# A change to a kernel

A Trainium2 kernel in raw Bass. Each change is traced through the code before it is run; then its result is given, and at the end why.

## The inputs

From the reference program:

~~~python
kernel_name = 'mk_xattn_ffn_d1_seqx_r8_160c64'
~~~

The reference program's inputs, by name, type and shape:

~~~text
x: float32 [4, 256, 256]
ctx_1024: float32 [4, 256, 128]
L0_xattn_Wq: float32 [128, 128]
L0_xattn_bq: float32 [128]
L0_xattn_Wk: float32 [128, 128]
L0_xattn_bk: float32 [128]
L0_ffn_gate_w: float32 [8, 256]
L0_ffn_w_gate: float32 [8, 128, 256]
L0_ffn_w_up: float32 [8, 128, 256]
L0_ffn_w_down: float32 [8, 256, 128]
L0_ffn_sh_gate: float32 [256, 256]
L0_ffn_sh_up: float32 [256, 256]
L0_ffn_sh_down: float32 [256, 256]
L0_ffn_se_gate_w: float32 [1, 256]
~~~

## The kernel

This version passes the check below. Parts that the changes do not touch are left out, as marked.

~~~python
from contextlib import ExitStack
import numpy as np
import concourse.bass as bass
from concourse import mybir
P = 128
B = 4
L = 256
D = 128
E = 8
LT = L // P
KT = L // P
NT = B * LT
HB = 2
N = HB * L
HALVES = B // HB
SH = 2
UNITS = E + SH
R = E + 2
# ... lines 19 to 25 stand in the diff
PAIRS = (BLOCKS + 1) // 2
JB = 2 * PAIRS
# ... lines 28 to 38 stand in the diff
ALU = mybir.AluOpType
ACT = mybir.ActivationFunctionType
AX = mybir.AxisListType
def xattn_moe_kernel(nc, proj, x, router, ffn, slots_dram, routed_dram, out):
    with ExitStack() as ctx:
        def sb(name, shape, dt=F32):
            return ctx.enter_context(nc.sbuf_tensor(name, shape, dt))
        def sem(name):
            return ctx.enter_context(nc.semaphore(name))
        bank = [ctx.enter_context(nc.psum_tensor(f"bank{i}", [P, 512], F32)) for i in range(8)]
# ... lines 49 to 58 stand in the diff
        iota8 = sb("iota8", [P, 2 * LT, E])
        before = sb("before", [P, P], BF16)
# ... lines 61 to 65 left out
        lane = sb("lane", [P, 1])
        qT = sb("qT", [P, B * L])
# ... lines 68 to 92 stand in the diff
        margin = sb("margin", [P, NT, 2])
        tanh_sb = sb("tanh_sb", [P, NT, 2])
# ... lines 95 to 99 left out
        tally = sb("tally", [P, B, LT + 1, E], BF16)
        sel = sb("sel", [P, LT, 2, E])
        slot = sb("slot", [P, NT, 2], I32)
        count = sb("count", [P, E + 1])
        pad_of = sb("pad_of", [P, E], I32)
        blocks_up = sb("blocks_up", [P, E], I32)
        blocks_of = sb("blocks_of", [P, E], I32)
# ... lines 107 to 111 left out
        row_of = sb("row_of", [P, JB], I32)
        expert_of = sb("expert_of", [P, JB], I32)
        left_step = sb("left_step", [P, E])
        left_terms = sb("left_terms", [P, JB, E])
        left = sb("left", [P, JB])
# ... lines 117 to 129 stand in the diff
        router_in = sem("router_in")
        ffn_in = [sem(f"ffn_in{u}") for u in range(UNITS)]
        xg_in = [sem(f"xg_in{i}") for i in range(NXG)]
# ... lines 133 to 147 stand in the diff
        pads_known, padded, zeros_ready = sem("pads_known"), sem("padded"), sem("zeros_ready")
# ... lines 149 to 174 stand in the diff
        E_BANK = [bank[4], bank[5], bank[1], bank[2]]
        PT_BANK = [bank[6], bank[3], bank[0], bank[7]]
        XM_BANK = [bank[4], bank[5], bank[1], bank[2]]
        XNT_BANK = [bank[6], bank[3], bank[0], bank[7]]
        SCORE_BANK, PREFIX_BANK = bank[4], bank[5]
        SH_GATE = [[bank[6], bank[1]], [bank[0], bank[1]]]
        SH_UP = [[bank[3], bank[2]], [bank[7], bank[2]]]
        SH_OUT = [[bank[6], bank[3]], [bank[0], bank[7]]]
        XG_BANK = [bank[6], bank[3]]
        GU_BANK = [bank[1], bank[2]]
        ACTT_BANK = [bank[4], bank[5]]
        Y_BANK = [bank[0], bank[7]]
# ... lines 187 to 193 stand in the diff
            return min(2, BLOCKS - 2 * p)
        def blocks_before(p):
# ... lines 196 to 198 left out
        def _(sp):
            for i, (c0, c1) in enumerate(((0, C0 + L), (C0 + L, C0 + N), (C0 + N, C0 + B * L))):
# ... lines 201 to 210 stand in the diff
            sp.wait_ge(pads_known, 1)
            for e in range(E):
                row = sp.value_load(pad_of[0:1, e:e + 1], min_val=e * EROWS, max_val=(e + 1) * EROWS - P)
                sp.dma_start(slots_dram[bass.ds(row, P), :], zeros[:]).then_inc(padded, 16)
            sp.wait_ge(table_ready, 1)
            sp.wait_ge(scattered, 16 * 2 * NT)
            sp.wait_ge(padded, 16 * (E + 1))
            for j in range(BLOCKS):
                if j >= NXG:
                    sp.wait_ge(xgT_ready, (j - NXG) // 2 + 1)
                    sp.wait_ge(place_ready, (j - NXG) // 2 + 1)
                row = sp.value_load(row_of[0:1, j:j + 1], min_val=0, max_val=(E + 1) * EROWS - P)
                sp.dma_start(xg[:, j % NXG, :], slots_dram[bass.ds(row, P), :]).then_inc(xg_in[j % NXG], 16)
            for i in range(NY):
                mine = [p for p in range(PAIRS) if p % NY == i]
                sp.wait_ge(y_sent[i], 16 * sum(blocks_in(p) for p in mine))
            for i in range(NT):
                sp.dma_start(back[:, i], routed_dram[i * 2 * P:(i + 1) * 2 * P, :].rearrange(
                    "(p a) n -> p a n", a=2)).then_inc(back_in[i], 16)
            for i in range(NT):
                sp.wait_ge(out_ready, i + 1)
                sp.dma_start(out[i], x1[:, i, :]).then_inc(out_stored, 16)
            sp.wait_ge(out_stored, 16 * NT)
        @block.gpsimd
        def _(pool):
            steps = [0]
            def then(ins):
# ... lines 238 to 253 stand in the diff
                for i in range(b * LT, (b + 1) * LT):
                    for a in range(2):
                        pool.indirect_dma_start(
                            out=slots_dram[:, :], out_offset=bass.IndirectOffsetOnAxis(ap=slot[:, i, a:a + 1], axis=0),
                            in_=rows[:, i, a, :], in_offset=None).then_inc(scattered, 16)
            def send_y(j):
# ... lines 260 to 262 left out
                pool.indirect_dma_start(
                    out=routed_dram[:, :], out_offset=bass.IndirectOffsetOnAxis(ap=place[:, j:j + 1], axis=0),
# ... lines 265 to 280 left out
            pool.iota(block_row[:], pattern=[[P, JB]], base=0, channel_multiplier=0,
# ... lines 282 to 306 stand in the diff
                send_y(j)
        @block.scalar
        def _(act):
            steps = [0]
            for b in range(B):
                tiles_b = slice(b * LT, (b + 1) * LT)
                act.dma_start(x_sb[:, tiles_b, :], x[tiles_b].rearrange("t p n -> p t n")).then_inc(x_in[b], 16)
            def store_qk(i):
                cols = slice(*CTX[i])
                act.wait_ge(qk_ready, 2 * i + 2)
                act.activation(qT[:, cols], Q_PS[i], ACT.Identity, bias=bq).then_inc(q_stored, 1)
                act.activation(kT[:, cols], K_PS[i], ACT.Identity, bias=bk).then_inc(k_stored, 1)
            def store_xT(b):
                act.wait_ge(xT_ready, b + 1)
                act.copy(xT[:, b], tiles(XT_BANK[b])).then_inc(xT_stored, 1)
            def load_table(func):
                act.activation(unread[:], unread_in[:], func)
            def exps(b):
                act.wait_ge(nmax_ready, b + 1)
                for t in range(LT):
                    i = b * LT + t
                    last = act.activation(pexp[:, b, t, :], tiles(E_BANK[b])[:, t, :], ACT.Exp,
                                          bias=nmax[:, i:i + 1], accum_out=psums[:, i:i + 1])
                last.then_inc(exp_ready, 1)
            def store_probT(b):
                act.wait_ge(probT_ready, b + 1)
# ... lines 333 to 350 stand in the diff
                act.activation(tanh_sb[:, half], margin[:, half], ACT.Tanh, scale=0.5).then_inc(tanh_ready, 1)
# ... lines 352 to 369 stand in the diff
                    act.wait_ge(r_act_ready, p - 1)
# ... lines 371 to 383 stand in the diff
                    mine = [q for q in range(p) if q % NY == p % NY]
                    act.wait_ge(y_sent[p % NY], 16 * sum(blocks_in(q) for q in mine))
                n = blocks_in(p)
                act.copy(y_sb[:, p % NY, 0:n, :], tiles(Y_BANK[p % 2])[:, 0:n, :]).then_inc(y_stored, 1)
# ... lines 388 to 390 left out
            store_xT(0)
            store_qk(1)
            exps(0)
# ... lines 394 to 442 stand in the diff
            steps = [0]
            def then(ins):
# ... lines 445 to 472 stand in the diff
                               negate=True).then_inc(nmax_ready, 1)
            def normalise(b):
                dve.wait_ge(exp_ready, b + 1)
                then(dve.reciprocal(rsum[:, b * LT:(b + 1) * LT], psums[:, b * LT:(b + 1) * LT]))
                for t in range(LT):
# ... lines 478 to 512 stand in the diff
                then(last)
                for i in range(b * LT, (b + 1) * LT):
                    last = dve.max_index(topi[:, i, :], top[:, i, :], score[:, i, 0:E])
                then(last)
                then(dve.tensor_tensor(picks[:, both], iota8[:].rearrange("p (t a) e -> p t a e", t=LT),
                                       topi[:, both, 0:2].rearrange("p t (a o) -> p t a o", o=1)
                                       .broadcast_to([P, LT, 2, E]), ALU.is_equal))
                dve.tensor_tensor(tally[:, b, 0:LT], picks[:, both, 0, :], picks[:, both, 1, :],
                                  ALU.add).then_inc(picked_ready, 1)
                dve.tensor_copy(margin[:, both, 1], score[:, both, E])
                dve.tensor_tensor(margin[:, both, 0], top[:, both, 0], top[:, both, 1],
                                  ALU.subtract).then_inc(margin_ready, 1)
# ... lines 525 to 528 left out
            def slots(b):
                both = slice(b * LT, (b + 1) * LT)
                dve.wait_ge(prefix_ready, b + 1)
                dve.tensor_tensor(sel[:], picks[:, both],
                                  prefix_of(b * LT, (b + 1) * LT).rearrange("p (t o e) -> p t o e", t=LT, o=1)
                                  .broadcast_to([P, LT, 2, E]), ALU.mult).then_inc(prefix_read, 1)
                dve.wait_ge(prefix_read, b + 1)
                with nc.allow_low_precision(reason="whole numbers"):
                    dve.tensor_reduce(slot[:, both], sel[:], AX.X, ALU.add).then_inc(slot_ready, 1)
# ... lines 538 to 541 left out
            def block_table():
# ... lines 543 to 554 left out
                dve.tensor_tensor(row_of[:], row_sum[:], block_row[:], ALU.add).then_inc(table_ready, 1)
            def block_ends():
                then(dve.tensor_tensor(left_step[:], count[:, 1:E + 1], count[:, 0:E], ALU.subtract))
                then(dve.scalar_tensor_tensor(left_step[:], blocks_of[:], float(P), left_step[:], ALU.mult, ALU.add))
                then(dve.tensor_tensor(left_terms[:], past[:], of_expert(left_step[:]), ALU.mult))
                then(dve.tensor_reduce(left[:], left_terms[:], AX.X, ALU.add))
                then(dve.scalar_tensor_tensor(left[:], left[:], count[:, 0:1], block_row[:], ALU.add, ALU.subtract))
                then(dve.tensor_scalar(valid[:], left[:], lane[:, 0:1], None, ALU.is_gt))
                then(dve.tensor_scalar(nowhere[:], valid[:], -float(PLACES), float(PLACES), ALU.mult, ALU.add))
            def shares(h):
                dve.wait_ge(tanh_ready, h + 1)
                half = slice(h * HB * LT, (h + 1) * HB * LT)
                dve.tensor_scalar(sgate[:, half], tanh_sb[:, half, 1], 0.5, 0.5, ALU.mult, ALU.add)
                dve.tensor_scalar(share0[:, half], tanh_sb[:, half, 0], 0.5, 0.5, ALU.mult, ALU.add)
                then(dve.tensor_scalar(share1[:, half], tanh_sb[:, half, 0], -0.5, 0.5, ALU.mult, ALU.add))
# ... lines 570 to 594 stand in the diff
                    last = dve.scalar_tensor_tensor(place[:, j:j + 1], xg[:, j % NXG, L:L + 1].bitcast(I32),
                                                    valid[:, j:j + 1], nowhere[:, j:j + 1], ALU.mult, ALU.add)
                last.then_inc(place_ready, 1)
            def routed_act(p):
                dve.wait_ge(r_silu_ready, p + 1)
                if p >= 2:
                    dve.wait_ge(actT_ready, p - 1)
# ... lines 602 to 613 stand in the diff
                                              ALU.mult, ALU.add))
                dve.scalar_tensor_tensor(x1[:, i, :], back[:, i, 1, :], share1[:, i:i + 1], x1[:, i, :],
                                         ALU.mult, ALU.add).then_inc(out_ready, 1)
# ... lines 617 to 623 left out
            moments1(2)
# ... lines 625 to 666 stand in the diff
            shares(0)
            base(0)
            block_ends()
# ... lines 670 to 688 stand in the diff
        def _(pe):
            def transpose4(dst, src):
                for k in range(KT):
# ... lines 692 to 699 left out
            def transpose_x(b):
# ... lines 701 to 703 left out
                transpose4(tiles(XT_BANK[b]), x_sb[:, b * LT:(b + 1) * LT, :]).then_inc(xT_ready, 1)
# ... lines 705 to 712 left out
            def transpose_prob(b):
                pe.wait_ge(prob_ready, b + 1)
                pe.wait_ge(xT_stored, (1, 2, 3, 4)[b])
                transpose4(tiles(PT_BANK[b]), pexp[:, b]).then_inc(probT_ready, 1)
            def attend(b):
                pe.wait_ge(xT_stored, b + 1)
                pe.wait_ge(probT_stored, b + 1)
                for t in range(LT):
                    for k in range(KT):
                        last = pe.matmul(tiles(XM_BANK[b])[:, t, :], xT[:, b, k, t * P:(t + 1) * P],
                                         probT[:, b % 2, k, :], start=(k == 0), stop=(k == KT - 1))
                last.then_inc(xm_ready, 1)
# ... lines 725 to 727 left out
            def transpose_xn(b):
                pe.wait_ge(xn_ready, b + 1)
# ... lines 730 to 747 stand in the diff
                pe.wait_ge(x1_ready, 2)
                pe.wait_ge(picked_ready, b + 1)
                if b:
                    pe.wait_ge(prefix_read, b)
                i0, i1, end = b * LT, b * LT + 1, (b + 1) * LT
                pe.matmul(prefix_of(i0, end), ones[:], tally[:, b, LT:, :].broadcast_to([P, LT, E]), start=True,
                          stop=False)
                pe.matmul(prefix_of(i1, end), ones[:], tally[:, b, 0, :], start=False, stop=False)
                last = pe.matmul(prefix_of(i0, end), before[:], tally[:, b, 0:LT, :], start=False, stop=True)
                if b == B - 1:
                    pe.matmul(prefix_of(NT, NT + 1), ones[:], no_region[:], start=True, stop=False)
                    for t in range(LT + 1):
                        pe.matmul(prefix_of(NT, NT + 1), ones[:], tally[:, b, t, :], start=False, stop=(t == LT))
                    for t in range(LT + 1):
                        last = pe.matmul(prefix_of(NT + 1, NT + 2), ones[:], tally[:, b, t, :], start=(t == 0),
# ... lines 763 to 779 stand in the diff
                    pe.wait_ge(sh_act_ready, 2)
                shared_hidden(h, u, 0, SH_GATE[h][u]).then_inc(sh_gate_ready, 1)
            def shared_up(h, u):
# ... lines 783 to 802 stand in the diff
                    pe.wait_ge(xg_in[j % NXG], 16 * (j // NXG + 1))
                    for k in range(KT):
# ... lines 805 to 832 stand in the diff
            def routed_down(p):
                if p < 2:
# ... lines 835 to 846 stand in the diff
            project(0)
# ... lines 848 to 861 left out
            attend(1)
# ... lines 863 to 892 stand in the diff
                routed_hidden(p)
                if p + 2 < PAIRS:
# ... lines 895 to 900 stand in the diff
           L0_ffn_w_up, L0_ffn_w_down, L0_ffn_sh_gate, L0_ffn_sh_up, L0_ffn_sh_down, L0_ffn_se_gate_w):
    import concourse.bacc as bacc
    from concourse.bass_utils import run_bass_kernel_spmd
    def rows(a):
        return np.asarray(a, dtype=np.float32)
    ctxT = rows(ctx_1024).reshape(B * L, D).T
    proj = np.concatenate([rows(L0_xattn_bq)[:, None], rows(L0_xattn_bk)[:, None], rows(L0_xattn_Wq).T,
                           rows(L0_xattn_Wk).T, ctxT], axis=1)
    router = np.concatenate([rows(L0_ffn_gate_w), rows(L0_ffn_se_gate_w), np.zeros((1, L), np.float32)], axis=0)
    router = router.T.reshape(KT, P, R).transpose(1, 0, 2)
# ... lines 911 to 917 left out
    ffn = np.concatenate([hidden, down.transpose(0, 2, 1)], axis=2)
# ... lines 919 to 928 left out
~~~

## The check

Each version is built for the chip and then run in the instruction-level simulator with its race detector on. The run must end, and the outputs must be finite and agree with the reference within bounds. A version can fail by a data race, a semaphore race, a deadlock, NaN or inf, wrong values, a read of memory that it has not written, or a refusal by the build. The simulator fills memory that was never written with NaN and refuses most reads of bytes that still belong to an earlier tile. The race detector takes semaphore waits and drains, with what follows from them, as order. Queue order serves between TensorE's matmuls and transposes, except in the row-tile case below; on another engine it does not order a compute instruction's write after an earlier compute instruction's read, whatever the distance. It also counts as data races, when nothing orders them, two engines on one PSUM bank and 32-partition quadrant, reads included; two matmuls from different row tiles of one tiling mode into one bank and quadrant; and two Pool instructions in which different Q7 cores both read or both write the same 16 partitions, the cores being counted from each operand's start partition. A wait on an engine's compute instruction covers its earlier compute instructions. Most reads of SBUF or PSUM bytes last written under another tensor's name are refused, padding included.

## Change 1, to the kernel above

~~~diff
--- before.py
+++ after.py
@@ -19,7 +19,6 @@
 WU = 3 * L
 EPS = 1e-5
 WARM = 7
-STAGES = 5
 EROWS = B * L + P
 ROW = L + 8
 BLOCKS = 2 * B * L // P + E - 1
@@ -28,11 +27,7 @@
 NXG = 6
 NY = 3
 PLACES = 2 * B * L
-RSQRT_SEED = float(0x5F1FFFF9)
-RSQRT_STEPS = 9
-RSQRT_A, RSQRT_B = 0.703952253, 2.38924456
 F32 = mybir.dt.float32
-F32R = mybir.dt.float32r
 BF16 = mybir.dt.bfloat16
 I32 = mybir.dt.int32
 U32 = mybir.dt.uint32
@@ -49,10 +44,7 @@
         proj_sb = sb("proj_sb", [P, 2 + 2 * D + B * L])
         x_sb = sb("x_sb", [P, NT, L])
         router_sb = sb("router_sb", [P, KT, R])
-        router_parts = sb("router_parts", [P, KT, 2, R], F32R)
-        ffn_sb = sb("ffn_sb", [P, STAGES, WU])
-        ffn_hi = sb("ffn_hi", [P, UNITS, WU], F32R)
-        ffn_lo = sb("ffn_lo", [P, UNITS, WU], F32R)
+        ffn_sb = sb("ffn_sb", [P, UNITS, WU])
         ident = sb("ident", [P, P])
         zeros = sb("zeros", [P, ROW])
         warm = sb("warm", [P, N], BF16)
@@ -68,25 +60,22 @@
         kT = sb("kT", [P, B * L])
         stats = sb("stats", [P, NT, 6])
         mv = sb("mv", [P, NT, 2])
-        veps = sb("veps", [P, NT])
-        seed = sb("seed", [P, NT], I32)
-        yy = sb("yy", [P, NT])
         rstd = sb("rstd", [P, NT])
         shift = sb("shift", [P, NT])
+        neg_half = sb("neg_half", [P, NT])
         xT = sb("xT", [P, B, KT, L])
         nmax = sb("nmax", [P, NT])
         psums = sb("psums", [P, NT])
         rsum = sb("rsum", [P, NT])
         pexp = sb("pexp", [P, B, LT, L])
         probT = sb("probT", [P, 2, KT, L])
-        xr = sb("xr", [P, NT, L])
         x1 = sb("x1", [P, NT, L])
         stats2 = sb("stats2", [P, NT, 6])
         mv2 = sb("mv2", [P, NT, 2])
         rstd2 = sb("rstd2", [P, NT])
+        shift2 = sb("shift2", [P, NT])
         rows = sb("rows", [P, NT, 2, ROW])
-        xnT_hi = sb("xnT_hi", [P, KT, B * L], F32R)
-        xnT_lo = sb("xnT_lo", [P, KT, B * L], F32R)
+        xnT = sb("xnT", [P, KT, B * L])
         score = sb("score", [P, NT, R])
         top = sb("top", [P, NT, 8])
         topi = sb("topi", [P, NT, 8], U32)
@@ -117,13 +106,13 @@
         valid = sb("valid", [P, JB])
         nowhere = sb("nowhere", [P, JB])
         place = sb("place", [P, JB], I32)
-        sh_hi = sb("sh_hi", [P, SH, N], F32R)
-        sh_lo = sb("sh_lo", [P, SH, N], F32R)
+        sh_silu = sb("sh_silu", [P, SH, N])
+        sh_act = sb("sh_act", [P, HALVES, SH, N])
         xg = sb("xg", [P, NXG, ROW])
-        xg_hi = sb("xg_hi", [P, 2, KT, 2, P], F32R)
-        xg_lo = sb("xg_lo", [P, 2, KT, 2, P], F32R)
-        r_hi = sb("r_hi", [P, 2, 2, P], F32R)
-        r_lo = sb("r_lo", [P, 2, 2, P], F32R)
+        xgT = sb("xgT", [P, 2, KT, 2, P])
+        r_silu = sb("r_silu", [P, 2, 2, P])
+        r_act = sb("r_act", [P, 2, 2, P])
+        r_actT = sb("r_actT", [P, 2, 2, P])
         y_sb = sb("y_sb", [P, NY, 2, L])
         proj_in = [sem("proj_in0"), sem("proj_in1"), sem("proj_in23")]
         x_in = [sem(f"x_in{b}") for b in range(B)]
@@ -133,15 +122,15 @@
         back_in = [sem(f"back_in{i}") for i in range(NT)]
         warm_ready, ident_ready, const_ready = sem("warm_ready"), sem("ident_ready"), sem("const_ready")
         pool_step, dve_step = sem("pool_step"), sem("dve_step")
-        router_split, ffn_hi_ready, ffn_split = sem("router_split"), sem("ffn_hi_ready"), sem("ffn_split")
         qk_ready, q_stored, k_stored = sem("qk_ready"), sem("q_stored"), sem("k_stored")
         xT_ready, xT_stored = sem("xT_ready"), sem("xT_stored")
-        shift_ready, xr_ready = sem("shift_ready"), sem("xr_ready")
+        moments_ready, rstd_ready = sem("moments_ready"), sem("rstd_ready")
+        moments2_ready, rstd2_ready, shift2_ready = sem("moments2_ready"), sem("rstd2_ready"), sem("shift2_ready")
         energy_ready, nmax_ready, exp_ready = sem("energy_ready"), sem("nmax_ready"), sem("exp_ready")
         prob_ready, probT_ready, probT_stored = sem("prob_ready"), sem("probT_ready"), sem("probT_stored")
-        xm_ready, x1_ready = sem("xm_ready"), sem("x1_ready")
+        xm_ready, x1_ready, x1_whole = sem("xm_ready"), sem("x1_ready"), sem("x1_whole")
         xn_ready, rows_ready = sem("xn_ready"), sem("rows_ready")
-        xnT_ready, xnT_hi_ready, xnT_lo_ready = sem("xnT_ready"), sem("xnT_hi_ready"), sem("xnT_lo_ready")
+        xnT_ready, xnT_stored = sem("xnT_ready"), sem("xnT_stored")
         score_ready, margin_ready, tanh_ready = sem("score_ready"), sem("margin_ready"), sem("tanh_ready")
         score_read, prefix_read = sem("score_read"), sem("prefix_read")
         picked_ready, prefix_ready, slot_ready = sem("picked_ready"), sem("prefix_ready"), sem("slot_ready")
@@ -149,26 +138,20 @@
         table_ready, scattered = sem("table_ready"), sem("scattered")
         sh_gate_ready, sh_up_ready = sem("sh_gate_ready"), sem("sh_up_ready")
         sh_silu_ready, sh_act_ready = sem("sh_silu_ready"), sem("sh_act_ready")
-        sh_hi_ready, sh_lo_ready = sem("sh_hi_ready"), sem("sh_lo_ready")
         sh_out_ready, base_ready = sem("sh_out_ready"), sem("base_ready")
-        xgT_ready, xg_hi_ready, xg_lo_ready = sem("xgT_ready"), sem("xg_hi_ready"), sem("xg_lo_ready")
+        xgT_ready, xgT_stored = sem("xgT_ready"), sem("xgT_stored")
         gu_ready, r_silu_ready, r_act_ready = sem("gu_ready"), sem("r_silu_ready"), sem("r_act_ready")
-        actT_ready, r_hi_ready, r_lo_ready = sem("actT_ready"), sem("r_hi_ready"), sem("r_lo_ready")
+        actT_ready, actT_stored = sem("actT_ready"), sem("actT_stored")
         y_ready, y_stored, place_ready = sem("y_ready"), sem("y_stored"), sem("place_ready")
         y_sent = [sem(f"y_sent{i}") for i in range(NY)]
         out_ready, out_stored = sem("out_ready"), sem("out_stored")
         back = rows[:, :, :, 0:L]
-        sh_silu = xT[:, 0:2].rearrange("p b k n -> p b (k n)")
-        sh_act = xT[:, 2:4].rearrange("p b k n -> p b (k n)")
-        r_silu = probT[:, 0].rearrange("p k (b n) -> p k b n", b=2)
-        r_act = probT[:, 1].rearrange("p k (b n) -> p k b n", b=2)
         bq, bk = proj_sb[:, 0:1], proj_sb[:, 1:2]
         wqT, wkT = proj_sb[:, 2:2 + D], proj_sb[:, 2 + D:2 + 2 * D]
         C0 = 2 + 2 * D
         ctxT = proj_sb[:, C0:C0 + B * L]
         CTX = [(0, L), (L, N), (N, B * L)]
         UNIT_ORDER = [E, E + 1] + list(range(E))
-        SPLIT_AT = {u: i for i, u in enumerate(UNIT_ORDER)}
         Q_PS = [bank[0][:, 0:L], bank[1][:, 0:L], bank[2][:, :]]
         K_PS = [bank[0][:, L:N], bank[1][:, L:N], bank[3][:, :]]
         XT_BANK = [bank[6], bank[7], bank[0], bank[7]]
@@ -187,7 +170,7 @@
         def tiles(ps):
             return ps[:, :].rearrange("p (t n) -> p t n", t=2)
         def scores_of(b):
-            return SCORE_BANK[:, b * LT * 2 * R:(b + 1) * LT * 2 * R]
+            return SCORE_BANK[:, b * LT * R:(b + 1) * LT * R].rearrange("p (t r) -> p t r", t=LT)
         def prefix_of(t0, t1):
             return PREFIX_BANK[:, t0 * E:t1 * E]
         def blocks_in(p):
@@ -201,10 +184,8 @@
                 if i == 2:
                     sp.dma_start(router_sb[:], router).then_inc(router_in, 16)
                 sp.dma_start(proj_sb[:, c0:c1], proj[:, c0:c1]).then_inc(proj_in[i], 16)
-            for i, u in enumerate(UNIT_ORDER):
-                if i >= STAGES:
-                    sp.wait_ge(ffn_split, i - STAGES + 1)
-                sp.dma_start(ffn_sb[:, i % STAGES, :], ffn[u]).then_inc(ffn_in[u], 16)
+            for u in UNIT_ORDER:
+                sp.dma_start(ffn_sb[:, u, :], ffn[u]).then_inc(ffn_in[u], 16)
             sp.wait_ge(zeros_ready, 1)
             sp.dma_start(slots_dram[E * EROWS:(E + 1) * EROWS, :].rearrange("(k p) n -> p k n", p=P), zeros[:].rearrange(
                 "p (o n) -> p o n", o=1).broadcast_to([P, EROWS // P, ROW])).then_inc(padded, 16)
@@ -238,16 +219,15 @@
                 steps[0] += 1
                 ins.then_inc(pool_step, 1)
                 pool.wait_ge(pool_step, steps[0])
-            def shift_x(b):
-                pool.wait_ge(shift_ready, 1)
-                for i in range(b * LT, (b + 1) * LT):
-                    last = pool.tensor_scalar(xr[:, i, :], x_sb[:, i, :], shift[:, i:i + 1], None, ALU.subtract)
-                last.then_inc(xr_ready, 1)
-            def split_lo(i):
-                u = UNIT_ORDER[i]
-                pool.wait_ge(ffn_hi_ready, i + 1)
-                pool.tensor_tensor(ffn_lo[:, u, :], ffn_sb[:, i % STAGES, :], ffn_hi[:, u, :].bitcast(F32),
-                                   ALU.subtract).then_inc(ffn_split, 1)
+            def rsqrt1():
+                pool.wait_ge(moments_ready, 1)
+                pool.scalar_tensor_tensor(rstd[:], mv[:, :, 1], EPS, neg_half[:], ALU.add, ALU.pow).then_inc(
+                    rstd_ready, 1)
+            def rsqrt2(b):
+                pool.wait_ge(moments2_ready, b + 1)
+                both = slice(b * LT, (b + 1) * LT)
+                pool.scalar_tensor_tensor(rstd2[:, both], mv2[:, both, 1], EPS, neg_half[:, both], ALU.add,
+                                          ALU.pow).then_inc(rstd2_ready, 1)
             def send_rows(b):
                 pool.wait_ge(slot_ready, b + 1)
                 pool.wait_ge(rows_ready, b + 1)
@@ -282,25 +262,17 @@
                       allow_small_or_imprecise_dtypes=True)
             pool.iota(lane[:], pattern=[[0, 1]], base=0, channel_multiplier=1,
                       allow_small_or_imprecise_dtypes=True)
+            then(pool.memset(neg_half[:], -0.5))
             then(pool.memset(rows[:, :, :, L:ROW], 0.0))
             pool.iota(rows[:, :, :, L].bitcast(I32), pattern=[[2 * P, NT], [1, 2]], base=0,
                       channel_multiplier=2).then_inc(const_ready, 1)
-            pool.wait_ge(router_in, 16)
-            then(pool.tensor_copy(router_parts[:, :, 0], router_sb[:]))
-            pool.tensor_tensor(router_parts[:, :, 1], router_sb[:], router_parts[:, :, 0].bitcast(F32),
-                               ALU.subtract).then_inc(router_split, 1)
-            shift_x(0)
-            shift_x(1)
-            split_lo(0)
-            shift_x(2)
-            split_lo(1)
-            shift_x(3)
-            for i in range(2, 6):
-                split_lo(i)
+            rsqrt1()
+            rsqrt2(0)
+            rsqrt2(1)
+            rsqrt2(2)
             send_rows(0)
+            rsqrt2(3)
             send_rows(1)
-            for i in range(6, UNITS):
-                split_lo(i)
             send_rows(2)
             send_rows(3)
             for j in range(BLOCKS):
@@ -333,18 +305,24 @@
                 if b >= 2:
                     act.wait_ge(xm_ready, b - 1)
                 act.copy(probT[:, b % 2], tiles(PT_BANK[b])).then_inc(probT_stored, 1)
-            def split_hi(i):
-                u = UNIT_ORDER[i]
-                act.wait_ge(ffn_in[u], 16)
-                act.copy(ffn_hi[:, u, :], ffn_sb[:, i % STAGES, :]).then_inc(ffn_hi_ready, 1)
+            def norm2(b):
+                act.wait_ge(shift2_ready, b + 1)
+                act.wait_ge(const_ready, 1)
+                for i in range(b * LT, (b + 1) * LT):
+                    last = act.activation(rows[:, i, 0, 0:L], x1[:, i, :], ACT.Identity, bias=shift2[:, i:i + 1],
+                                          scale=rstd2[:, i:i + 1])
+                last.then_inc(xn_ready, 1)
             def second_rows(b):
                 act.wait_ge(xn_ready, b + 1)
-                act.wait_ge(const_ready, 1)
-                last = act.copy(rows[:, b * LT:(b + 1) * LT, 1, 0:L], rows[:, b * LT:(b + 1) * LT, 0, 0:L])
-                last.then_inc(rows_ready, 1)
-            def store_xnT_hi(b):
+                act.copy(rows[:, b * LT:(b + 1) * LT, 1, 0:L],
+                         rows[:, b * LT:(b + 1) * LT, 0, 0:L]).then_inc(rows_ready, 1)
+            def store_xnT(b):
                 act.wait_ge(xnT_ready, b + 1)
-                act.copy(xnT_hi[:, :, b * L:(b + 1) * L], tiles(XNT_BANK[b])).then_inc(xnT_hi_ready, 1)
+                act.copy(xnT[:, :, b * L:(b + 1) * L], tiles(XNT_BANK[b])).then_inc(xnT_stored, 1)
+            def whole_x1(b):
+                for i in range(b * LT, (b + 1) * LT):
+                    last = act.activation(x1[:, i, :], x1[:, i, :], ACT.Identity, bias=shift[:, i:i + 1])
+                last.then_inc(x1_whole, 1)
             def routing_tanh(h):
                 act.wait_ge(margin_ready, (h + 1) * HB)
                 half = slice(h * HB * LT, (h + 1) * HB * LT)
@@ -352,18 +330,13 @@
             def shared_silu(h, u):
                 act.wait_ge(sh_gate_ready, h * SH + u + 1)
                 act.activation(sh_silu[:, u, :], SH_GATE[h][u][:, :], ACT.Silu).then_inc(sh_silu_ready, 1)
-            def shared_hi(h, u):
-                act.wait_ge(sh_act_ready, h * SH + u + 1)
-                if h:
-                    act.wait_ge(sh_out_ready, h)
-                act.copy(sh_hi[:, u, :], sh_act[:, u, :]).then_inc(sh_hi_ready, 1)
-            def gathered_hi(p):
+            def store_xgT(p):
                 act.wait_ge(xgT_ready, p + 1)
                 if p >= 2:
                     act.wait_ge(gu_ready, p - 1)
                 n = blocks_in(p)
-                act.copy(xg_hi[:, p % 2, :, 0:n, :], XG_BANK[p % 2][:, :].rearrange(
-                    "p (k b n) -> p k b n", k=KT, b=2)[:, :, 0:n, :]).then_inc(xg_hi_ready, 1)
+                act.copy(xgT[:, p % 2, :, 0:n, :], XG_BANK[p % 2][:, :].rearrange(
+                    "p (k b n) -> p k b n", k=KT, b=2)[:, :, 0:n, :]).then_inc(xgT_stored, 1)
             def routed_silu(p):
                 act.wait_ge(gu_ready, p + 1)
                 if p >= 2:
@@ -371,13 +344,13 @@
                 n = blocks_in(p)
                 act.activation(r_silu[:, p % 2, 0:n, :], tiles(GU_BANK[p % 2])[:, 0:n, 0:P],
                                ACT.Silu).then_inc(r_silu_ready, 1)
-            def routed_hi(p):
+            def store_actT(p):
                 act.wait_ge(actT_ready, p + 1)
                 if p >= 2:
                     act.wait_ge(y_ready, p - 1)
                 n = blocks_in(p)
-                act.copy(r_hi[:, p % 2, 0:n, :], ACTT_BANK[p % 2][:, 0:n * P].rearrange(
-                    "p (b n) -> p b n", b=n)).then_inc(r_hi_ready, 1)
+                act.copy(r_actT[:, p % 2, 0:n, :], ACTT_BANK[p % 2][:, 0:n * P].rearrange(
+                    "p (b n) -> p b n", b=n)).then_inc(actT_stored, 1)
             def store_y(p):
                 act.wait_ge(y_ready, p + 1)
                 if p >= NY:
@@ -394,49 +367,44 @@
             store_xT(1)
             store_qk(2)
             exps(1)
-            split_hi(0)
             store_xT(2)
             store_probT(0)
-            store_xT(3)
             exps(2)
             store_probT(1)
+            store_xT(3)
             exps(3)
-            split_hi(1)
             store_probT(2)
             load_table(ACT.Silu)
-            split_hi(2)
-            store_xnT_hi(0)
+            norm2(0)
+            norm2(1)
+            store_xnT(0)
             store_probT(3)
-            store_xnT_hi(1)
             second_rows(0)
+            norm2(2)
+            store_xnT(1)
             second_rows(1)
-            split_hi(3)
-            split_hi(4)
-            store_xnT_hi(2)
+            norm2(3)
+            shared_silu(0, 0)
+            store_xnT(2)
             second_rows(2)
-            shared_silu(0, 0)
-            store_xnT_hi(3)
+            store_xnT(3)
             second_rows(3)
-            shared_hi(0, 0)
             shared_silu(0, 1)
-            shared_hi(0, 1)
             routing_tanh(0)
-            for i in range(5, UNITS):
-                split_hi(i)
+            for b in range(B):
+                whole_x1(b)
+            shared_silu(1, 0)
             routing_tanh(1)
-            for u in range(SH):
-                shared_silu(1, u)
-            for u in range(SH):
-                shared_hi(1, u)
-            gathered_hi(0)
-            gathered_hi(1)
+            shared_silu(1, 1)
+            store_xgT(0)
+            store_xgT(1)
             for p in range(PAIRS):
                 routed_silu(p)
                 if p + 2 < PAIRS:
-                    gathered_hi(p + 2)
+                    store_xgT(p + 2)
                 if p >= 1:
                     store_y(p - 1)
-                routed_hi(p)
+                store_actT(p)
             store_y(PAIRS - 1)
         @block.vector
         def _(dve):
@@ -445,28 +413,18 @@
                 steps[0] += 1
                 ins.then_inc(dve_step, 1)
                 dve.wait_ge(dve_step, steps[0])
-            def rsqrt(m, y, i0, i1):
-                n = slice(i0, i1)
-                v, s, t = veps[:, n], seed[:, n], yy[:, n]
-                then(dve.tensor_scalar(v, m[:, n, 1], EPS, None, ALU.add))
-                then(dve.tensor_scalar(s, v.bitcast(I32), 1, None, ALU.logical_shift_right))
-                then(dve.tensor_scalar(y[:, n].bitcast(I32), s, -1.0, RSQRT_SEED, ALU.mult, ALU.add))
-                for a, c in ((-RSQRT_A, RSQRT_A * RSQRT_B), (-0.5, 1.5)):
-                    c = -RSQRT_B if a != -0.5 else c
-                    then(dve.scalar_tensor_tensor(t, y[:, n], a, y[:, n], ALU.mult, ALU.mult))
-                    then(dve.tensor_tensor(t, t, v, ALU.mult))
-                    c = RSQRT_A * RSQRT_B if a != -0.5 else 1.5
-                    then(dve.scalar_tensor_tensor(y[:, n], t, c, y[:, n], ALU.add, ALU.mult))
             def moments(src, st, m, b):
                 for i in range(b * LT, (b + 1) * LT):
                     last = dve.bn_stats(st[:, i, :], src[:, i, :])
                 then(last)
                 for i in range(b * LT, (b + 1) * LT):
                     last = dve.bn_aggr(m[:, i, :], st[:, i, :])
-                then(last)
+                return last
             def moments1(b):
                 dve.wait_ge(x_in[b], 16)
-                moments(x_sb, stats, mv, b)
+                last = moments(x_sb, stats, mv, b)
+                if b == B - 1:
+                    last.then_inc(moments_ready, 1)
             def row_max(b):
                 dve.wait_ge(energy_ready, b + 1)
                 dve.reduce_max(nmax[:, b * LT:(b + 1) * LT], tiles(E_BANK[b]), AX.X,
@@ -478,35 +436,28 @@
                     i = b * LT + t
                     last = dve.tensor_scalar(pexp[:, b, t, :], pexp[:, b, t, :], rsum[:, i:i + 1], None, ALU.mult)
                 last.then_inc(prob_ready, 1)
-            def norm1():
-                rsqrt(mv, rstd, 0, NT)
-                dve.tensor_tensor(shift[:], mv[:, :, 0], rstd[:], ALU.mult).then_inc(shift_ready, 1)
+            def shift1():
+                dve.wait_ge(rstd_ready, 1)
+                dve.scalar_tensor_tensor(shift[:], mv[:, :, 0], -1.0, rstd[:], ALU.mult, ALU.mult)
             def add_attention(b):
-                dve.wait_ge(xr_ready, b + 1)
                 dve.wait_ge(xm_ready, b + 1)
                 for t in range(LT):
                     i = b * LT + t
                     last = dve.scalar_tensor_tensor(x1[:, i, :], tiles(XM_BANK[b])[:, t, :], rstd[:, i:i + 1],
-                                                    xr[:, i, :], ALU.mult, ALU.add)
+                                                    x_sb[:, i, :], ALU.mult, ALU.add)
                 last.then_inc(x1_ready, 1)
             def moments2(b):
                 dve.wait_ge(x1_ready, b + 1)
-                moments(x1, stats2, mv2, b)
-            def norm2(b):
-                for i in range(b * LT, (b + 1) * LT):
-                    last = dve.tensor_scalar(rows[:, i, 0, 0:L], x1[:, i, :], mv2[:, i, 0:1], rstd2[:, i:i + 1],
-                                             ALU.subtract, ALU.mult)
-                last.then_inc(xn_ready, 1)
-            def store_xnT_lo(b):
-                dve.wait_ge(xnT_hi_ready, b + 1)
-                cols = slice(b * L, (b + 1) * L)
-                dve.tensor_tensor(xnT_lo[:, :, cols], tiles(XNT_BANK[b]), xnT_hi[:, :, cols].bitcast(F32),
-                                  ALU.subtract).then_inc(xnT_lo_ready, 1)
+                moments(x1, stats2, mv2, b).then_inc(moments2_ready, 1)
+            def shift2_of(b):
+                dve.wait_ge(rstd2_ready, b + 1)
+                both = slice(b * LT, (b + 1) * LT)
+                dve.scalar_tensor_tensor(shift2[:, both], mv2[:, both, 0], -1.0, rstd2[:, both], ALU.mult,
+                                         ALU.mult).then_inc(shift2_ready, 1)
             def top_two(b):
                 both = slice(b * LT, (b + 1) * LT)
                 dve.wait_ge(score_ready, b + 1)
-                dve.tensor_reduce(score[:, both], scores_of(b).rearrange("p (t i r) -> p t r i", t=LT, i=2), AX.X,
-                                  ALU.add).then_inc(score_read, 1)
+                dve.tensor_copy(score[:, both], scores_of(b)).then_inc(score_read, 1)
                 dve.wait_ge(score_read, b + 1)
                 for i in range(b * LT, (b + 1) * LT):
                     last = dve.max(top[:, i, :], score[:, i, 0:E])
@@ -570,25 +521,16 @@
             def shared_act(h, u):
                 dve.wait_ge(sh_silu_ready, h * SH + u + 1)
                 dve.wait_ge(sh_up_ready, h * SH + u + 1)
-                dve.tensor_tensor(sh_act[:, u, :], SH_UP[h][u][:, :], sh_silu[:, u, :],
+                dve.tensor_tensor(sh_act[:, h, u, :], SH_UP[h][u][:, :], sh_silu[:, u, :],
                                   ALU.mult).then_inc(sh_act_ready, 1)
-            def shared_lo(h, u):
-                dve.wait_ge(sh_hi_ready, h * SH + u + 1)
-                dve.tensor_tensor(sh_lo[:, u, :], sh_act[:, u, :], sh_hi[:, u, :].bitcast(F32),
-                                  ALU.subtract).then_inc(sh_lo_ready, 1)
             def base(h):
-                dve.wait_ge(sh_out_ready, h + 1)
+                dve.wait_ge(sh_out_ready, (h + 1) * HB)
+                dve.wait_ge(x1_whole, (h + 1) * HB)
                 for t in range(HB * LT):
                     i = h * HB * LT + t
                     last = dve.scalar_tensor_tensor(x1[:, i, :], tiles(SH_OUT[h][t // 2])[:, t % 2, :],
                                                     sgate[:, i:i + 1], x1[:, i, :], ALU.mult, ALU.add)
                 last.then_inc(base_ready, 1)
-            def gathered_lo(p):
-                dve.wait_ge(xg_hi_ready, p + 1)
-                n = blocks_in(p)
-                dve.tensor_tensor(xg_lo[:, p % 2, :, 0:n, :], XG_BANK[p % 2][:, :].rearrange(
-                    "p (k b n) -> p k b n", k=KT, b=2)[:, :, 0:n, :], xg_hi[:, p % 2, :, 0:n, :].bitcast(F32),
-                                  ALU.subtract).then_inc(xg_lo_ready, 1)
             def places(p):
                 for j in range(2 * p, 2 * p + blocks_in(p)):
                     dve.wait_ge(xg_in[j % NXG], 16 * (j // NXG + 1))
@@ -602,12 +544,6 @@
                 n = blocks_in(p)
                 dve.tensor_tensor(r_act[:, p % 2, 0:n, :], tiles(GU_BANK[p % 2])[:, 0:n, P:2 * P],
                                   r_silu[:, p % 2, 0:n, :], ALU.mult).then_inc(r_act_ready, 1)
-            def routed_lo(p):
-                dve.wait_ge(r_hi_ready, p + 1)
-                n = blocks_in(p)
-                dve.tensor_tensor(r_lo[:, p % 2, 0:n, :], ACTT_BANK[p % 2][:, 0:n * P].rearrange(
-                    "p (b n) -> p b n", b=n), r_hi[:, p % 2, 0:n, :].bitcast(F32),
-                                  ALU.subtract).then_inc(r_lo_ready, 1)
             def finish(i):
                 dve.wait_ge(back_in[i], 16)
                 then(dve.scalar_tensor_tensor(x1[:, i, :], back[:, i, 0, :], share0[:, i:i + 1], x1[:, i, :],
@@ -625,42 +561,32 @@
             row_max(1)
             moments1(3)
             normalise(0)
-            norm1()
+            shift1()
             normalise(1)
             row_max(2)
             add_attention(0)
             moments2(0)
             row_max(3)
             add_attention(1)
+            shift2_of(0)
             moments2(1)
             normalise(2)
-            rsqrt(mv2, rstd2, 0, 2 * LT)
-            dve.wait_ge(const_ready, 1)
-            norm2(0)
-            norm2(1)
+            shift2_of(1)
             normalise(3)
-            store_xnT_lo(0)
             add_attention(2)
             moments2(2)
-            rsqrt(mv2, rstd2, 2 * LT, 3 * LT)
-            norm2(2)
-            store_xnT_lo(1)
             top_two(0)
+            shift2_of(2)
             add_attention(3)
             moments2(3)
-            rsqrt(mv2, rstd2, 3 * LT, 4 * LT)
-            norm2(3)
             slots(0)
-            store_xnT_lo(2)
             top_two(1)
+            shift2_of(3)
             slots(1)
             shared_act(0, 0)
-            shared_lo(0, 0)
-            store_xnT_lo(3)
             top_two(2)
             slots(2)
             shared_act(0, 1)
-            shared_lo(0, 1)
             top_two(3)
             slots(3)
             block_table()
@@ -670,19 +596,13 @@
             shares(1)
             shared_act(1, 0)
             shared_act(1, 1)
-            shared_lo(1, 0)
-            shared_lo(1, 1)
+            places(0)
             base(1)
-            gathered_lo(0)
-            places(0)
-            gathered_lo(1)
             places(1)
             for p in range(PAIRS):
                 routed_act(p)
                 if p + 2 < PAIRS:
-                    gathered_lo(p + 2)
                     places(p + 2)
-                routed_lo(p)
             for i in range(NT):
                 finish(i)
         @block.tensor
@@ -730,18 +650,17 @@
                 pe.wait_ge(probT_stored, b + 1)
                 transpose4(tiles(XNT_BANK[b]), rows[:, b * LT:(b + 1) * LT, 0, :]).then_inc(xnT_ready, 1)
             def route(b):
-                pe.wait_ge(router_split, 1)
-                pe.wait_ge(x1_ready, 1)
-                pe.wait_ge(xnT_lo_ready, b + 1)
-                if b:
+                if b == 0:
+                    pe.wait_ge(router_in, 16)
+                    pe.wait_ge(x1_ready, 1)
+                else:
                     pe.wait_ge(score_read, b)
+                pe.wait_ge(xnT_stored, b + 1)
                 for t in range(LT):
                     cols = slice(b * L + t * P, b * L + (t + 1) * P)
-                    parts = [(a, k) for k in range(KT) for a in (xnT_lo, xnT_hi)]
-                    for i, (a, k) in enumerate(parts):
-                        last = pe.matmul(scores_of(b)[:, t * 2 * R:(t + 1) * 2 * R], a[:, k, cols],
-                                         router_parts[:, k].rearrange("p i r -> p (i r)"),
-                                         start=(i == 0), stop=(i == len(parts) - 1))
+                    for k in range(KT):
+                        last = pe.matmul(scores_of(b)[:, t, :], xnT[:, k, cols], router_sb[:, k, :],
+                                         start=(k == 0), stop=(k == KT - 1))
                 last.then_inc(score_ready, 1)
             def prefix(b):
                 pe.wait_ge(const_ready, 1)
@@ -763,17 +682,14 @@
                                          stop=(t == LT))
                 last.then_inc(prefix_ready, 1)
             def shared_hidden(h, u, kind, ps):
-                unit = E + u
-                for i, (w, a, ready) in enumerate(((ffn_hi, xnT_hi, xnT_hi_ready), (ffn_lo, xnT_hi, xnT_hi_ready),
-                                                   (ffn_hi, xnT_lo, xnT_lo_ready))):
-                    pe.wait_ge(ready, (h + 1) * HB)
-                    for k in range(KT):
-                        c = k * L + kind * P
-                        last = pe.matmul(ps[:, :], w[:, unit, c:c + P], a[:, k, h * N:(h + 1) * N],
-                                         start=(i == 0 and k == 0), stop=(i == 2 and k == KT - 1))
+                for k in range(KT):
+                    c = k * L + kind * P
+                    last = pe.matmul(ps[:, :], ffn_sb[:, E + u, c:c + P], xnT[:, k, h * N:(h + 1) * N],
+                                     start=(k == 0), stop=(k == KT - 1))
                 return last
             def shared_gate(h, u):
-                pe.wait_ge(ffn_split, u + 1)
+                pe.wait_ge(ffn_in[E + u], 16)
+                pe.wait_ge(xnT_stored, (h + 1) * HB)
                 if h == 0:
                     pe.wait_ge(x1_ready, 2 + u)
                 elif u == 1:
@@ -783,20 +699,18 @@
                 if h == 0:
                     pe.wait_ge(x1_ready, 3 + u)
                 shared_hidden(h, u, 1, SH_UP[h][u]).then_inc(sh_up_ready, 1)
-            def shared_down(h):
-                pe.wait_ge(sh_lo_ready, (h + 1) * SH)
-                for t in range(HB * LT):
+            def shared_down(h, c):
+                pe.wait_ge(sh_act_ready, (h + 1) * SH)
+                for t in range(c * LT, (c + 1) * LT):
                     for u in range(SH):
-                        for a, w in ((sh_hi, ffn_hi), (sh_hi, ffn_lo), (sh_lo, ffn_hi)):
-                            last = pe.matmul(tiles(SH_OUT[h][t // 2])[:, t % 2, :], a[:, u, t * P:(t + 1) * P],
-                                             w[:, E + u, 2 * L:3 * L], start=(u == 0 and a is sh_hi and w is ffn_hi),
-                                             stop=(u == SH - 1 and a is sh_lo))
+                        last = pe.matmul(tiles(SH_OUT[h][t // 2])[:, t % 2, :], sh_act[:, h, u, t * P:(t + 1) * P],
+                                         ffn_sb[:, E + u, 2 * L:3 * L], start=(u == 0), stop=(u == SH - 1))
                 last.then_inc(sh_out_ready, 1)
             def gather_T(p):
                 if p < 2:
                     pe.wait_ge(base_ready, 1)
                 else:
-                    pe.wait_ge(xg_lo_ready, p - 1)
+                    pe.wait_ge(xgT_stored, p - 1)
                 ps = XG_BANK[p % 2][:, :].rearrange("p (k b n) -> p k b n", k=KT, b=2)
                 for b in range(blocks_in(p)):
                     j = 2 * p + b
@@ -805,28 +719,28 @@
                         last = pe.transpose(ps[:, k, b, :], xg[:, j % NXG, k * P:(k + 1) * P], ident[:])
                 last.then_inc(xgT_ready, 1)
             chosen = [None] * JB
+            def choose(p):
+                for j in range(2 * p, 2 * p + blocks_in(p)):
+                    chosen[j] = pe.value_load(expert_of[0:1, j:j + 1], min_val=0, max_val=E)
             def routed_hidden(p):
                 if p < 2:
                     pe.wait_ge(sh_act_ready, 4)
                 else:
                     pe.wait_ge(r_act_ready, p - 1)
-                pe.wait_ge(xg_lo_ready, p + 1)
+                pe.wait_ge(xgT_stored, p + 1)
                 for b in range(blocks_in(p)):
-                    j = 2 * p + b
-                    chosen[j] = pe.value_load(expert_of[0:1, j:j + 1], min_val=0, max_val=E)
-                    u = bass.ds(chosen[j], 1)
-                    for i, (w, a) in enumerate(((ffn_hi, xg_hi), (ffn_lo, xg_hi), (ffn_hi, xg_lo))):
-                        for k in range(KT):
-                            last = pe.matmul(tiles(GU_BANK[p % 2])[:, b, :], a[:, p % 2, k, b, :],
-                                             w[:, u, k * L:(k + 1) * L].rearrange("p o n -> p (o n)"),
-                                             start=(i == 0 and k == 0), stop=(i == 2 and k == KT - 1))
+                    u = bass.ds(chosen[2 * p + b], 1)
+                    for k in range(KT):
+                        last = pe.matmul(tiles(GU_BANK[p % 2])[:, b, :], xgT[:, p % 2, k, b, :],
+                                         ffn_sb[:, u, k * L:(k + 1) * L].rearrange("p o n -> p (o n)"),
+                                         start=(k == 0), stop=(k == KT - 1))
                 last.then_inc(gu_ready, 1)
             def act_T(p):
                 pe.wait_ge(r_act_ready, p + 1)
                 if p < 2:
                     pe.wait_ge(table_ready, 1)
                 else:
-                    pe.wait_ge(r_lo_ready, p - 1)
+                    pe.wait_ge(actT_stored, p - 1)
                 for b in range(blocks_in(p)):
                     last = pe.transpose(ACTT_BANK[p % 2][:, b * P:(b + 1) * P], r_act[:, p % 2, b, :], ident[:])
                 last.then_inc(actT_ready, 1)
@@ -835,12 +749,11 @@
                     pe.wait_ge(base_ready, 2)
                 else:
                     pe.wait_ge(y_stored, p - 1)
-                pe.wait_ge(r_lo_ready, p + 1)
+                pe.wait_ge(actT_stored, p + 1)
                 for b in range(blocks_in(p)):
                     u = bass.ds(chosen[2 * p + b], 1)
-                    for i, (a, w) in enumerate(((r_hi, ffn_hi), (r_hi, ffn_lo), (r_lo, ffn_hi))):
-                        last = pe.matmul(tiles(Y_BANK[p % 2])[:, b, :], a[:, p % 2, b, :],
-                                         w[:, u, 2 * L:3 * L].rearrange("p o n -> p (o n)"), start=(i == 0), stop=(i == 2))
+                    last = pe.matmul(tiles(Y_BANK[p % 2])[:, b, :], r_actT[:, p % 2, b, :],
+                                     ffn_sb[:, u, 2 * L:3 * L].rearrange("p o n -> p (o n)"), start=True, stop=True)
                 last.then_inc(y_ready, 1)
             pe.wait_ge(warm_ready, 1)
             warm_up(WARM)
@@ -863,30 +776,34 @@
             transpose_prob(2)
             attend(2)
             transpose_xn(0)
-            route(0)
             transpose_prob(3)
             attend(3)
+            route(0)
             transpose_xn(1)
             route(1)
+            prefix(0)
             shared_gate(0, 0)
-            prefix(0)
+            shared_up(0, 0)
             transpose_xn(2)
-            shared_up(0, 0)
             prefix(1)
+            shared_gate(0, 1)
             route(2)
-            shared_gate(0, 1)
             transpose_xn(3)
+            shared_up(0, 1)
             prefix(2)
-            shared_up(0, 1)
             route(3)
-            shared_down(0)
+            shared_down(0, 0)
             prefix(3)
+            shared_down(0, 1)
             for u in range(SH):
                 shared_gate(1, u)
                 shared_up(1, u)
-            shared_down(1)
+            shared_down(1, 0)
+            shared_down(1, 1)
             pe.wait_ge(table_ready, 1)
-            pe.wait_ge(ffn_split, UNITS)
+            for u in range(E):
+                pe.wait_ge(ffn_in[u], 16)
+            choose(0)
             gather_T(0)
             gather_T(1)
             for p in range(PAIRS):
@@ -895,6 +812,8 @@
                     gather_T(p + 2)
                 if p >= 1:
                     routed_down(p - 1)
+                if p + 1 < PAIRS:
+                    choose(p + 1)
                 act_T(p)
             routed_down(PAIRS - 1)
 def kernel(x, ctx_1024, L0_xattn_Wq, L0_xattn_bq, L0_xattn_Wk, L0_xattn_bk, L0_ffn_gate_w, L0_ffn_w_gate,
~~~

### Trace

1. Hunks in order.
- Constants: `STAGES`, the `RSQRT_*` constants and `F32R` go.
- Buffers: `ffn_sb` becomes [P, UNITS, WU]; all hi/lo splits, `xr`, `veps`, `seed`, `yy` go; `neg_half`, `shift2`, `xnT`, `sh_silu`, `sh_act`, `xgT`, `r_silu`, `r_act`, `r_actT` appear.
- Semaphores: the split ones go; `moments_ready`, `rstd_ready`, `moments2_ready`, `rstd2_ready`, `shift2_ready`, `x1_whole`, `xnT_stored`, `xgT_stored`, `actT_stored` come. The aliases onto `xT` and `probT` go.
- `scores_of` halves its width. SP loads all ten units without throttle.
- Pool: `rsqrt1`, `rsqrt2` with `ALU.pow` replace `shift_x` and `split_lo`.
- ACT: `norm2`, `store_xnT`, `whole_x1`, `store_xgT`, `store_actT`; order changed.
- DVE: `moments` returns its last; `shift1`, `shift2_of`; lo parts go; `base` waits change.
- PE: single fp32 passes, `shared_down(h, c)`, `choose(p)`, new order.

2. Space. `ffn_*` per partition was 15360 + 2·30720 bytes and is now 30720. `sh_silu` + `sh_act` take 4096 + 8192 against 8192 for `sh_hi`/`sh_lo`. `xr` (8192) and one `xnT` (8192) go. The sum falls, so no limit is approached.

3. Values of x1. Old: xm·rstd + (x − mean·rstd). New: xm·rstd + x, with `shift` = −mean·rstd added in `whole_x1`. A constant per row cancels in the second normalisation, and `norm2` gives x1·rstd2 − mean2·rstd2. The arithmetic is equal.

4. First moments. Does Pool read `mv` complete? `moments1(3)` increments `moments_ready` on its last bn_aggr, which covers the earlier ones on DVE. `neg_half` was written through `then(...)`, so Pool has waited for it. `shift1` waits `rstd_ready`, which also orders its read of `mv`. `shift1` increments nothing; `whole_x1` on ACT reads `shift` after `shift2_ready` 4, from later DVE instructions, so it is covered.

5. Operands of the new Pool op: all SBUF, fp32, [P,8] or [P,2], partition start 0, no PSUM. The Trainium skill does not say whether Pool takes `scalar_tensor_tensor` with pow; nothing printed refuses it. This stays a residual doubt.

6. Second moments. `moments2(b)` → `moments2_ready` → `rsqrt2(b)` → `rstd2_ready` → `shift2_of(b)` → `shift2_ready` → `norm2(b)`. Counts are 1 to 4, one each. `mv2` read by `shift2_of` is ordered through the chain.

7. Is x1 overwritten in `whole_x1` while ACT's own `norm2` still reads it? Queue order would not serve. `second_rows(3)` has `act.wait_ge(xn_ready, 4)`, and `xn_ready` comes from `norm2`, so all four reads have finished. The DVE bn_stats reads precede `shift2_ready` 4. `base(0)` waits `x1_whole` 2 and `base(1)` waits 4, so the following writes are ordered too.

8. Removed wait `dve.wait_ge(const_ready, 1)`. DVE uses `iota8` in `top_two(0)` and later `lane`, `block_row`. `shift1` waited for `rstd_ready`, issued on Pool after the iotas, and a wait covers earlier instructions; `score_ready` also descends from `norm2(0)`, which waits `const_ready`. Closed. Pool's DMA of the `rows` pads follows `rows_ready`, whose ACT chain includes `const_ready`.

9. Early ACT order: `store_xT(3)` now follows `store_probT(1)`. `transpose_prob(1)` needs `xT_stored` 2 only, `attend(1)` needs 2; only `transpose_prob(3)` (bank 7) and `attend(3)` need 4. The unprinted PE lines 848 to 861 are unchanged; no printed wait before `attend(1)` asks for 4.

10. Deadlock walk of the middle.
- ACT `norm2(1)` needs `shift2_of(1)`, after `normalise(2)`, which needs `exps(2)`, earlier on ACT.
- `store_xnT(0)` needs `transpose_xn(0)`, after `attend(2)`, which needs `store_probT(2)`, earlier.
- `store_probT(3)` needs `normalise(3)`, after `shift2_of(1)`. Satisfied.
- `norm2(2)` needs `shift2_of(2)`, after `top_two(0)`: `route(0)` needs `attend(3)` (`probT_stored` 4, done) and `xnT_stored` 1 (done).
- `norm2(3)` needs `shift2_of(3)`, after `slots(0)` and `top_two(1)`, and Pool's `rsqrt2(3)`, after `send_rows(0)`. That needs `slot_ready` 1 and `rows_ready` 1; `second_rows(0)` is before `norm2(2)`. `prefix(0)` and `route(1)` need `xnT_stored` 2, stored before `norm2(3)`. No cycle.
- `store_xnT(3)` needs `transpose_xn(3)`, after `route(2)` (`xnT_stored` 3, earlier on ACT; `score_read` 2).
- `prefix(3)` follows `shared_down(0, 0)`, which needs `sh_act_ready` 2; DVE has both acts before `slots(3)`.

11. Banks. `route(0)` writes bank 4 after `x1_ready` 1; later routes wait `score_read` b. Each [P,10] group closes before the next `start=True`, so cleared bits harm nothing. `shared_gate(0,0)` in bank 6 and `shared_up(0,0)` in bank 3 follow `xnT_stored` 2, when ACT has read XNT banks 6 and 3. Gate/up (0,1) in banks 1 and 2 wait `x1_ready` 3 and 4. `shared_down(0, c)` in 6 and 3 waits `sh_act_ready` 2, covering silu and act reads. For h=1, banks 0 and 7 need `xnT_stored` 4; banks 1 and 2 have `sh_act_ready` 2. All closed.

12. `sh_silu[:, 0]` rewritten by `shared_silu(1, 0)`: it waits `sh_gate_ready` 3, from PE after `shared_down` waited `sh_act_ready` 2, so the DVE read is finished. `sh_act` has a slot per half and is never reused. `sh_out_ready` reaches 2 and 4, matching `(h + 1) * HB`.

13. Routed loop. BLOCKS = 23, PAIRS = 12. p=0: `choose(0)` after `table_ready`; `gather_T(0)` and (1) after `base_ready` 1; `routed_hidden(0)` needs `xgT_stored` 1 and `sh_act_ready` 4. ACT `store_xgT(2)` waits `gu_ready` 1; `gather_T(2)` waits `xgT_stored` 1. p=1: `routed_down(0)` needs `actT_stored` 1, at ACT's end of trip 0, and `base_ready` 2. p=5: `r_silu` slot needs `r_act_ready` 4, `r_act` needs `actT_ready` 4, `r_actT` needs `y_ready` 4, `ACTT_BANK` needs `actT_stored` 4. Last p=11 has one block; `choose(12)` is guarded. At most four `chosen` values live, as before.

14. Weights. Chosen units 0 to 7 are waited by the `ffn_in[u]` loop; unit 8 (padding, `max_val=E`) and 9 by `shared_gate`. Index 8 lies inside ten units. `places(0)` before `base(1)` needs only SP's gathers, which need no base.

15. Forecast: no unordered pair or cycle was found. The riskiest access is the in-place x1 write in `whole_x1`, closed by `act.wait_ge(xn_ready, b + 1)` in `second_rows(3)`. The remaining doubt is Pool's pow. A pass is expected.

Verdict before the run: it passes the check (chance of passing: 86 in 100).

### Result

The version was refused by the build.

~~~text
ValueError: I-590: Engine Pool is invalid for TensorScalarPtr instruction. Must be DVE. A scalar_tensor_tensor runs only on the Vector engine (DVE), and the compiler refuses the program. Use nc.vector.scalar_tensor_tensor
  line 845, in kernel: xattn_moe_kernel(nc, *args, slots_dram, routed_dram, out)
  line 215, in xattn_moe_kernel: @block.gpsimd
  line 269, in _: rsqrt1()
  line 224, in rsqrt1: pool.scalar_tensor_tensor(rstd[:], mv[:, :, 1], EPS, neg_half[:], ALU.add, ALU.pow).then_inc(
~~~

## Trying a fix

The message refuses an engine, not an operand: `scalar_tensor_tensor` runs only on the Vector engine. It stops at line 224, reached from `rsqrt1()` at line 269, the first such call in the `pool` block. Step 5 left this question open as a doubt. The change set it off by adding `pool.scalar_tensor_tensor` to compute `(mv + EPS) ** neg_half`; `rsqrt2` makes the same call and would be refused next. `shift1` and `shift2_of` already use `dve`. A repair has to give Pool the same arithmetic in instructions of other kinds. The earlier kernel ran `pool.tensor_scalar` and `pool.tensor_tensor`, so an add and then a pow keep the root on Pool and `neg_half` in use. The pow reads what the add wrote, so `then` must stand between them.

~~~diff
--- before.py
+++ after.py
@@ -222,11 +222,11 @@
             def rsqrt1():
                 pool.wait_ge(moments_ready, 1)
-                pool.scalar_tensor_tensor(rstd[:], mv[:, :, 1], EPS, neg_half[:], ALU.add, ALU.pow).then_inc(
-                    rstd_ready, 1)
+                then(pool.tensor_scalar(rstd[:], mv[:, :, 1], EPS, None, ALU.add))
+                pool.tensor_tensor(rstd[:], rstd[:], neg_half[:], ALU.pow).then_inc(rstd_ready, 1)
             def rsqrt2(b):
                 pool.wait_ge(moments2_ready, b + 1)
                 both = slice(b * LT, (b + 1) * LT)
-                pool.scalar_tensor_tensor(rstd2[:, both], mv2[:, both, 1], EPS, neg_half[:, both], ALU.add,
-                                          ALU.pow).then_inc(rstd2_ready, 1)
+                then(pool.tensor_scalar(rstd2[:, both], mv2[:, both, 1], EPS, None, ALU.add))
+                pool.tensor_tensor(rstd2[:, both], rstd2[:, both], neg_half[:, both], ALU.pow).then_inc(rstd2_ready, 1)
             def send_rows(b):
                 pool.wait_ge(slot_ready, b + 1)
~~~

Both refused calls are gone, and the two replacement kinds already ran on Pool. `then` orders the pow after the add; `rstd_ready` and `rstd2_ready` still rise once per call, on the finished root, so every waiting count holds. No space is added. The remaining risk is that the build refuses `ALU.pow` in a Pool `tensor_tensor`, or that the refusal hid a later fault in the reordered engines. The walk of banks and waits found none, so a pass is likelier. Chance of passing: 80 in 100.

The patched version passed the check.

The run confirms both replacements: the build accepts Pool's `tensor_scalar` add and `tensor_tensor` pow, and the check passes, though the patched version was not run on a chip. The patch cures the fault and gives up only the fused form: each root now takes two instructions with a `then` wait. The message states its rule for every `scalar_tensor_tensor`, so it covers the old `rsqrt2` as well, though no run tested the two replacements apart. Keeping the root on Pool was a choice, and not something a repair has to do, as the try put it: the kernel before the change computed the root by `rsqrt` in the `dve` block.

## Why change 1 failed

The deciding rule comes from the build's own message: the instruction behind `scalar_tensor_tensor` belongs to the Vector engine, whatever its operands and ALU operations. Before the change the printed lines kept to it: the root was computed by `rsqrt` in the `dve` block, where that call is accepted, and the printed arithmetic on Pool used `tensor_scalar` and `tensor_tensor`.

On a chip. The build refuses this version, so no program exists and nothing reaches a chip.

The trace in hindsight. Step 5 went wrong. It looked at the refused instruction, found "all SBUF, fp32", wrote that "nothing printed refuses it" and left the engine as a residual doubt. Legal operands were taken as nearly enough, and step 15 narrowed the doubt to "Pool's pow" and forecast a pass. The patched version keeps `ALU.pow` on Pool and passes, so the pow was not the fault.

The printed code gave a warning, though no proof. Each printed `scalar_tensor_tensor` of the passing kernel is issued as `dve.`. The printed compute calls on Pool are `tensor_scalar`, `tensor_tensor`, `tensor_copy`, `memset` and `iota`. The call on Pool was therefore a pairing of instruction and engine with no printed precedent.

The deciding steps that hold are 4 and 6, for the chains around the two roots, and 10 and 11, for the waits and banks of the new order. The patched version keeps those orderings.

To carry over. When a change moves work to another engine, check that the builder accepts that exact instruction on that engine, apart from operand memory and dtype. In particular, `scalar_tensor_tensor` is refused on Pool, while the separate `tensor_scalar` and `tensor_tensor` of this repair are accepted.
